# A change to a kernel

A Trainium2 kernel in raw Bass for eight cores. Each change is traced through the code before it is run; then its result is given, and at the end why.

## The inputs

From the reference program:

~~~python
kernel_name = 'mk_seq_postln_d1_jaxref_1024_094fe8'
~~~

The reference program's inputs, by name, type and shape, before any split over the cores:

~~~text
L0_attn_x: float32 [16, 2048, 1024]
L0_attn_in_proj_w: float32 [1024, 4096]
L0_attn_conv_w: float32 [2048, 1, 4]
L0_attn_conv_b: float32 [2048]
L0_attn_x_proj_w: float32 [2048, 96]
L0_attn_dt_proj_w: float32 [64, 2048]
L0_attn_dt_proj_b: float32 [2048]
L0_attn_A_log: float32 [2048, 16]
L0_attn_D: float32 [2048]
L0_attn_out_proj_w: float32 [2048, 1024]
L0_attn_fg_w: float32 [1024, 1024]
L0_attn_fg_b: float32 [1024]
L0_ffn_Wg: float32 [1024, 8]
L0_ffn_bg: float32 [8]
L0_ffn_We: float32 [1024, 1024]
L0_ffn_be: float32 [1024]
~~~

## The kernel

This version passes the check below. Parts that the changes do not touch are left out, as marked.

~~~python
import numpy as np
from contextlib import ExitStack
import concourse.bass as bass
import concourse.mybir as mybir
from concourse.ap import AP as RawAP
from concourse.bass_utils import run_bass_kernel_spmd
F32 = mybir.dt.float32
BF16 = mybir.dt.bfloat16
AF = mybir.ActivationFunctionType
ALU = mybir.AluOpType
D = 1024
DI = 2048
S = 2048
N = 16
DTR = 64
BLOC = 2
CS = 512
SH = 1024
NCORE = 8
NDC = DI // 128
NMC = D // 128
EPS = 1e-5
NIT = BLOC * (S // CS)
NG = 4
GN = N // NG
SEG = SH + 1
NSEG = BLOC * (S // SH)
NU = NSEG * NDC
def bcast(src_ap, parts, n):
    return RawAP(src_ap.tensor, src_ap.offset, [[0, parts], [1, n]])
def ap3(t, offset, dims):
    base = t[:, :]
    return RawAP(base.tensor, base.offset + offset, dims)
def wait(eng, sem, value):
    if value > 0:
        eng.wait_ge(sem, value)
class Chain:
    def __init__(self, eng, sem):
        self.eng, self.sem, self.n = eng, sem, 0
    def mark(self, ins):
        ins.then_inc(self.sem, 1)
        self.n += 1
    def settle(self):
        self.eng.wait_ge(self.sem, self.n)
def stage_c_order(k):
# ... lines 46 to 48 left out
    last = ["s0", "s1", "s2", "out"] if 2 <= k else []
# ... lines 50 to 57 left out
def build_nc():
    nc = bass.Bass("TRN2", target_bir_lowering=False)
    x_fm = nc.dram_tensor("x_fm", [BLOC, D, S], F32, kind="ExternalInput").ap()
    w_in = nc.dram_tensor("w_in", [D, 2 * DI], F32, kind="ExternalInput").ap()
    w_xp = nc.dram_tensor("w_xp", [DI, 96], F32, kind="ExternalInput").ap()
    w_dt = nc.dram_tensor("w_dt", [DTR, DI], F32, kind="ExternalInput").ap()
    w_out = nc.dram_tensor("w_out", [DI, D], F32, kind="ExternalInput").ap()
    w_fg = nc.dram_tensor("w_fg", [D, D], F32, kind="ExternalInput").ap()
    w_wg = nc.dram_tensor("w_wg", [D, 8], F32, kind="ExternalInput").ap()
    w_we = nc.dram_tensor("w_we", [D, D], F32, kind="ExternalInput").ap()
    conv_w = nc.dram_tensor("conv_w", [DI, 4], F32, kind="ExternalInput").ap()
    conv_b = nc.dram_tensor("conv_b", [DI], F32, kind="ExternalInput").ap()
    dt_b = nc.dram_tensor("dt_b", [DI], F32, kind="ExternalInput").ap()
    a_log = nc.dram_tensor("a_log", [DI, N], F32, kind="ExternalInput").ap()
    d_vec = nc.dram_tensor("d_vec", [DI], F32, kind="ExternalInput").ap()
    fg_b = nc.dram_tensor("fg_b", [D], F32, kind="ExternalInput").ap()
    bg = nc.dram_tensor("bg", [8], F32, kind="ExternalInput").ap()
    be = nc.dram_tensor("be", [D], F32, kind="ExternalInput").ap()
    out_fm = nc.dram_tensor("out_fm", [BLOC, D, S], F32,
                            kind="ExternalOutput").ap()
    u_hbm = nc.dram_tensor("u_hbm", [BLOC, NDC, 128, S], BF16, kind="Internal").ap()
    z_hbm = nc.dram_tensor("z_hbm", [BLOC, NDC, 128, S], BF16, kind="Internal").ap()
    y_hbm = nc.dram_tensor("y_hbm", [BLOC, NDC, 128, S], BF16, kind="Internal").ap()
    xdblb_hbm = nc.dram_tensor("xdblb_hbm", [32, BLOC * S], BF16, kind="Internal").ap()
    ident_hbm = nc.dram_tensor("ident_hbm", [128, 128], BF16, kind="Internal").ap()
    with ExitStack() as top:
        block = top.enter_context(nc.Block())
        def sem(name):
            return top.enter_context(nc.semaphore(name))
        def sb(name, shape, dt=F32, stack=top):
            return stack.enter_context(nc.sbuf_tensor(name, shape, dt))
        def ps(name, shape, stack=top):
            return stack.enter_context(nc.psum_tensor(name, shape, F32))
        warena = sb("warena", [128, 32832], BF16)
# ... lines 92 to 95 left out
        ident = sb("ident", [128, 128], BF16)
        ab = ExitStack()
        wxp = sb("wxp", [128, NDC * 96], BF16, ab)
        wdt = sb("wdt", [64, DI], BF16, ab)
        xdbl_b = sb("xdbl_b", [96, BLOC * S], BF16, ab)
        acol = sb("acol", [128, NDC * N], F32, ab)
        cw = sb("cw", [128, NDC * 4], F32, ab)
        cb = sb("cb", [128, NDC], F32, ab)
        dtbc = sb("dtbc", [128, NDC], F32, ab)
        dcol = sb("dcol", [128, NDC], F32, ab)
        hstate = sb("hstate", [128, NDC * N], F32, ab)
        def w_in_ap(kc, mc):
            return warena[:, kc * 4096 + mc * 128:kc * 4096 + (mc + 1) * 128]
        def w_out_ap(dc, mc):
            return warena[:, dc * 1024 + mc * 128:dc * 1024 + (mc + 1) * 128]
        def w_fg_ap(kc, mc):
            return warena[:, 16384 + kc * 1024 + mc * 128:
                          16384 + kc * 1024 + (mc + 1) * 128]
        def w_we_ap(kc, mc):
            return warena[:, 24576 + kc * 1024 + mc * 128:
                          24576 + kc * 1024 + (mc + 1) * 128]
        def w_wg_ap(kc):
            return warena[:, 32768 + kc * 8:32768 + (kc + 1) * 8]
        sa = ExitStack()
        wstage = sb("wstage", [128, 4096], F32, sa)
# ... lines 121 to 123 left out
        xs = [sb(f"xs{i}", [128, 8 * CS], F32, sa) for i in range(2)]
        xbb = [sb(f"xb{i}", [128, 8 * CS], BF16, sa) for i in range(2)]
# ... lines 126 to 130 left out
        xdbl = sb("xdbl", [96, BLOC * S], F32, sa)
        psA = [ps(f"psA{i}", [128, CS], sa) for i in range(4)]
        psX = ps("psX", [96, CS], sa)
        sa.close()
        st = ExitStack()
        dabg = [sb(f"dabg{i}", [128, GN * SEG], F32, st) for i in range(2)]
        dubg = sb("dubg", [128, GN * SEG], BF16, st)
        hbg = [sb(f"hbg{i}", [128, GN * SEG], BF16, st) for i in range(2)]
        prodg = [sb(f"prodg{i}", [128, GN * SH], BF16, st) for i in range(2)]
        dt32 = [sb(f"dt32{i}", [128, SH], F32, st) for i in range(2)]
        rawb = sb("rawb", [128, SH], F32, st)
        tmpb = sb("tmpb", [128, SH], F32, st)
        dub16 = [sb(f"dub16{i}", [128, SH], BF16, st) for i in range(2)]
        u_sb = [sb(f"usb{i}", [128, SH], BF16, st) for i in range(2)]
        z_sb = [sb(f"zsb{i}", [128, SH], BF16, st) for i in range(2)]
        y32 = sb("y32", [128, SH], F32, st)
        ybf = [sb(f"ybf{i}", [128, SH], BF16, st) for i in range(2)]
        psD = ps("psD", [128, SH], st)
        psY = ps("psY", [128, SH], st)
        st.close()
# ... lines 151 to 185 left out
        s_idld = sem("s_idld")
# ... lines 187 to 189 left out
        s_wdt = sem("s_wdt")
        s_vec = sem("s_vec")
# ... lines 192 to 203 left out
        s_xdbl = sem("s_xdbl")
        s_xdb = sem("s_xdb")
        s_bcst = sem("s_bcst")
        s_bc = sem("s_bc")
        s_uz = [sem("s_uz0"), sem("s_uz1")]
        s_dtmm = sem("s_dtmm")
        s_raw = sem("s_raw")
        s_min = sem("s_min")
        s_sp = sem("s_sp")
        s_dt = sem("s_dt")
        s_da = sem("s_da")
        s_scan = sem("s_scan")
        s_prod = sem("s_prod")
        s_ymm = sem("s_ymm")
        s_yd = sem("s_yd")
        s_y = sem("s_y")
        s_yst = [sem("s_yst0"), sem("s_yst1")]
        s_zero = sem("s_zero")
# ... lines 222 to 251 left out
        NST = 2 * NIT
        def sp_program(e):
# ... lines 254 to 257 left out
            e.dma_start(out=diag, in_=onebf[:, :],
                        allow_slow_non_contiguous=True).then_inc(s_iddg, 16)
            e.wait_ge(s_iddg, 16)
            e.dma_start(out=ident[:, :], in_=ident_hbm).then_inc(s_idld, 16)
            for kc in range(8):
                wait(e, s_wcast, kc)
# ... lines 264 to 268 left out
            e.wait_ge(s_wcast, 8)
            e.dma_start(out=wstage[0:64, 0:DI], in_=w_dt).then_inc(s_wdt, 16)
            for dc in range(NDC):
                d0, d1 = dc * 128, (dc + 1) * 128
                e.dma_start(out=alst[:, dc * 16:(dc + 1) * 16],
                            in_=a_log[d0:d1, :]).then_inc(s_vec, 16)
                e.dma_start(out=cw[:, dc * 4:(dc + 1) * 4],
                            in_=conv_w[d0:d1, :]).then_inc(s_vec, 16)
                e.dma_start(out=cb[:, dc:dc + 1],
                            in_=conv_b[d0:d1].unsqueeze(1)).then_inc(s_vec, 16)
                e.dma_start(out=dtbc[:, dc:dc + 1],
                            in_=dt_b[d0:d1].unsqueeze(1)).then_inc(s_vec, 16)
                e.dma_start(out=dcol[:, dc:dc + 1],
                            in_=d_vec[d0:d1].unsqueeze(1)).then_inc(s_vec, 16)
            for mc in range(NMC):
                m0, m1 = mc * 128, (mc + 1) * 128
                e.dma_start(out=fgbc[:, mc:mc + 1],
                            in_=fg_b[m0:m1].unsqueeze(1)).then_inc(s_vec2, 16)
                e.dma_start(out=bec[:, mc:mc + 1],
                            in_=be[m0:m1].unsqueeze(1)).then_inc(s_vec2, 16)
            e.dma_start(out=bgrep[:, :],
                        in_=bcast(bg.unsqueeze(0), 128, 8)).then_inc(s_vec2, 16)
            def load_x(it):
                b, sc = divmod(it, S // CS)
                par = it % 2
                xsb = xs[par][:, :]
                xfb = x_fm[b, :, sc * CS:sc * CS + CS]
                wait(e, s_xb, it - 1)
                e.dma_start(
                    out=RawAP(xsb.tensor, xsb.offset,
                              [[8 * CS, 128], [CS, 8], [1, CS]]),
                    in_=RawAP(xfb.tensor, xfb.offset,
                              [[S, 128], [128 * S, 8], [1, CS]])
                ).then_inc(s_x[par], 16)
# ... lines 303 to 328 left out
            e.wait_ge(s_xdb, 1)
            e.dma_start(out=xdblb_hbm[:, :], in_=xdbl_b[64:96, :]).then_inc(s_bcst, 16)
            e.wait_ge(s_bcst, 16)
            e.wait_ge(s_ust, 64 * NIT)
            e.wait_ge(s_zst, 64 * NIT)
            wab = warena[:, :]
            for seg in range(NSEG):
                b, sh = divmod(seg, S // SH)
                h0 = sh * SH
                col0 = b * S + h0
                e.wait_ge(s_in, 32 * NIT)
                wait(e, s_prod, NG * NDC * seg)
                for grp in range(4):
                    r0 = grp * 8
                    xh = xdblb_hbm[r0, col0:col0 + SH]
                    e.dma_start(
                        out=RawAP(wab.tensor, wab.offset + r0 * SH,
# ... lines 346 to 348 left out
                    ).then_inc(s_bc, 16)
                def load_uz(g):
                    dc, p = g % NDC, g % 2
                    wait(e, s_y, g - 1)
                    e.dma_start(out=u_sb[p][:, :],
                                in_=u_hbm[b, dc, :, h0:h0 + SH]).then_inc(s_uz[p], 16)
                    e.dma_start(out=z_sb[p][:, :],
                                in_=z_hbm[b, dc, :, h0:h0 + SH]).then_inc(s_uz[p], 16)
                load_uz(seg * NDC)
                for dc in range(NDC):
# ... lines 359 to 361 left out
                    e.wait_ge(s_y, g + 1)
                    e.dma_start(out=y_hbm[b, dc, :, h0:h0 + SH],
                                in_=ybf[g % 2][:, :]).then_inc(s_yst[g % 2], 16)
            for p in range(2):
                e.wait_ge(s_yst[p], 16 * (NU // 2))
            n = 0
            for dc in range(NDC):
# ... lines 369 to 418 left out
        def pe_program(e):
            for it in range(NIT):
# ... lines 421 to 423 left out
                for mc in range(32):
# ... lines 425 to 427 left out
                    if mc < 4 or mc >= 20:
                        wait(e, s_z, 16 * it + (mc - 19 if mc >= 20 else 0))
                    for kc in range(8):
                        mm = e.matmul(psA[mc % 4][:, :], w_in_ap(kc, mc),
                                      xbb[par][:, kc * CS:(kc + 1) * CS],
                                      start=(kc == 0), stop=(kc == 7))
                    mm.then_inc(s_in, 1)
                e.wait_ge(s_u, 16 * (it + 1))
                e.wait_ge(s_dvew, 1)
                wait(e, s_xdbl, it)
                for dc in range(NDC):
                    mm = e.matmul(psX[:, :], wxp[:, dc * 96:(dc + 1) * 96],
                                  ub[:, dc * CS:(dc + 1) * CS],
                                  start=(dc == 0), stop=(dc == NDC - 1))
                mm.then_inc(s_xp, 1)
            e.wait_ge(s_xdb, 1)
            e.wait_ge(s_z, 16 * NIT)
            e.wait_ge(s_idld, 16)
            def glue(g):
                seg, dc = divmod(g, NDC)
                col0 = seg * SH
                wait(e, s_raw, g)
                for hh in (0, 512):
                    mm = e.matmul(psD[:, hh:hh + 512],
                                  wdt[:, dc * 128:(dc + 1) * 128],
                                  xdbl_b[0:64, col0 + hh:col0 + hh + 512],
                                  start=True, stop=True)
                mm.then_inc(s_dtmm, 1)
            for seg in range(NSEG):
                glue(seg * NDC)
                for dc in range(NDC):
                    g = seg * NDC + dc
                    if dc + 1 < NDC:
                        glue(g + 1)
                    wait(e, s_yd, g)
                    for q in range(NG):
                        e.wait_ge(s_prod, g * NG + q + 1)
                        for j in range(GN):
                            for hh in (0, 512):
                                mm = e.matmul(psY[:, hh:hh + 512], ident[:, :],
                                              prodg[q % 2][:, j * SH + hh:
                                                           j * SH + hh + 512],
                                              start=(q == 0 and j == 0),
                                              stop=(q == NG - 1 and j == GN - 1))
                        mm.then_inc(s_ymm, 1)
            e.wait_ge(s_y, NU)
            e.wait_ge(s_k, 3)
            e.wait_ge(s_wc, NDC + 2 * NMC)
            pb = 0
            nstat = 0
            for k in range(NIT + 2):
                for kind, it, what in stage_c_order(k):
# ... lines 480 to 502 left out
                    elif what == "s0":
                        L = ln1[par]
# ... lines 505 to 558 left out
                    elif kind == "A" and what[0] == "e":
                        for mc in (what[1], what[1] + 1):
# ... lines 561 to 567 left out
                            for kc in range(NMC):
                                mm = e.matmul(psN[pp][:, :], w_we_ap(kc, mc),
                                              xlnb[:, kc * CS:(kc + 1) * CS],
                                              start=(kc == 0), stop=(kc == NMC - 1))
                            mm.then_inc(s_mme, 1)
        def act_program(e):
            own = Chain(e, s_act)
            e.wait_ge(s_vec, 16 * 5 * NDC)
            e.activation(out=acol[:, :], in_=alst[:, :],
                         func=AF.Exp).then_inc(s_aexp, 1)
            for it in range(NIT):
                for mc in range(32):
                    e.wait_ge(s_in, it * 32 + mc + 1)
                    if mc < 16:
                        xp = mc % 2
                        wait(e, s_conv, it * 16 + mc - 1)
                        e.activation(out=xi_pad[xp][:, 3:3 + CS], in_=psA[mc % 4][:, :],
                                     func=AF.Copy).then_inc(s_xi, 1)
                        for dc in ([mc - 1] if mc >= 1 else []) + ([15] if mc == 15 else []):
                            e.wait_ge(s_conv, it * 16 + dc + 1)
# ... lines 588 to 590 left out
                            e.activation(out=ub[:, dc * CS:(dc + 1) * CS],
                                         in_=cacc[dc % 2][:, :], func=AF.Silu,
                                         bias=cb[:, dc:dc + 1]).then_inc(s_u, 1)
                    else:
                        zc = mc - 16
                        if zc == 0:
                            wait(e, s_zst, 64 * it)
                        e.activation(out=z_all[:, zc * CS:(zc + 1) * CS],
                                     in_=psA[mc % 4][:, :],
                                     func=AF.Silu).then_inc(s_z, 1)
            e.wait_ge(s_xdb, 1)
            e.wait_ge(s_ust, 64 * NIT)
            e.wait_ge(s_zst, 64 * NIT)
            e.wait_ge(s_bcst, 16)
            e.wait_ge(s_zero, 2)
            def glue(g):
                dc = g % NDC
                e.wait_ge(s_dtmm, g + 1)
                wait(e, s_dt, g)
                e.activation(out=rawb[:, :], in_=psD[:, :], func=AF.Identity,
                             bias=dtbc[:, dc:dc + 1]).then_inc(s_raw, 1)
                e.wait_ge(s_min, g + 1)
                own.mark(e.activation(out=tmpb[:, :], in_=tmpb[:, :], func=AF.Exp))
                own.settle()
                e.activation(out=tmpb[:, :], in_=tmpb[:, :], func=AF.Ln,
                             bias=1.0).then_inc(s_sp, 1)
            def decays(g):
                dc, p = g % NDC, g % 2
                e.wait_ge(s_dt, g + 1)
                for q in range(NG):
                    wait(e, s_scan, g * NG + q - 1)
                    for j in range(GN):
                        n = q * GN + j
                        a = e.activation(
                            out=dabg[q % 2][:, j * SEG + 1:j * SEG + 1 + SH],
                            in_=dt32[p][:, :], func=AF.Exp,
                            scale=acol[:, dc * 16 + n:dc * 16 + n + 1])
                    a.then_inc(s_da, 1)
            for seg in range(NSEG):
                glue(seg * NDC)
                for dc in range(NDC):
                    g = seg * NDC + dc
                    if dc + 1 < NDC:
                        glue(g + 1)
                    decays(g)
            e.wait_ge(s_y, NU)
            e.wait_ge(s_vec2, 16 * (2 * NMC + 1))
            nstat = 0
            for k in range(NIT + 2):
                for kind, it, what in stage_c_order(k):
                    par = it % 2
                    if kind == "F" and what != "load":
# ... lines 643 to 646 left out
                        e.activation(out=fgb2[:, mh * CS:(mh + 1) * CS],
                                     in_=psF[pp][:, :], func=AF.Sigmoid,
                                     bias=fgbc[:, mc:mc + 1]).then_inc(s_fgm, 1)
                        e.activation(out=nfb[:, mh * CS:(mh + 1) * CS],
                                     in_=psN[pp][:, :],
# ... lines 652 to 665 left out
                    elif what == "sm1":
                        e.wait_ge(s_lg, it + 1)
                        e.activation(out=lgt[:, :], in_=lgt[:, :],
                                     func=AF.Exp).then_inc(s_ex, 1)
        def dve_program(e):
            own = Chain(e, s_dve)
            e.memset(ones32[:, :], 1.0).then_inc(s_const, 1)
            e.memset(ident[:, :], 0.0).then_inc(s_const, 1)
            e.memset(onebf[:, :], 1.0).then_inc(s_const, 1)
            for kc in range(8):
                e.wait_ge(s_win, 16 * (kc + 1))
                e.tensor_copy(warena[:, kc * 4096:(kc + 1) * 4096],
                              wstage[:, :]).then_inc(s_wcast, 1)
            e.wait_ge(s_wxp, 16 * NDC)
            e.tensor_copy(wxp[:, :], vstage[:, :]).then_inc(s_dvew, 1)
            e.wait_ge(s_wdt, 16)
            own.mark(e.tensor_copy(wdt[:, :], wstage[0:64, 0:DI]))
# ... lines 683 to 685 left out
            e.wait_ge(s_vec, 16 * 5 * NDC)
            for it in range(NIT):
# ... lines 688 to 694 left out
                e.tensor_copy(xbb[par][:, :], xs[par][:, :]).then_inc(s_xb, 1)
# ... lines 696 to 717 left out
                e.tensor_copy(xdbl[:, it * CS:(it + 1) * CS],
                              psX[:, :]).then_inc(s_xdbl, 1)
            e.wait_ge(s_xdbl, NIT)
            e.tensor_copy(xdbl_b[:, :], xdbl[:, :]).then_inc(s_xdb, 1)
            e.wait_ge(s_bcst, 16)
            e.wait_ge(s_ust, 64 * NIT)
            e.wait_ge(s_zst, 64 * NIT)
            e.memset(dabg[0][:, :], 0.0).then_inc(s_zero, 1)
            e.memset(dabg[1][:, :], 0.0).then_inc(s_zero, 1)
            def glue(g):
                p = g % 2
                e.wait_ge(s_raw, g + 1)
                e.tensor_scalar(tmpb[:, :], rawb[:, :], 30.0, None,
                                ALU.min).then_inc(s_min, 1)
                e.wait_ge(s_sp, g + 1)
                e.tensor_max(dt32[p][:, :], tmpb[:, :], rawb[:, :]).then_inc(s_dt, 1)
                e.wait_ge(s_uz[p], 32 * (g // 2 + 1))
                e.wait_ge(s_dt, g + 1)
                own.mark(e.tensor_tensor(dub16[p][:, :], dt32[p][:, :], u_sb[p][:, :],
                                         ALU.mult))
            def group(g, q):
                seg, dc = divmod(g, NDC)
                sh = seg % (S // SH)
                i, n0, gp, p = g * NG + q, q * GN, q % 2, g % 2
                icols = ap3(dubg, 0, [[GN * SEG, 128], [SEG, GN], [1, 1]])
                hcols = hstate[:, dc * 16 + n0:dc * 16 + n0 + GN]
                if sh == 0:
                    own.mark(e.memset(icols, 0.0))
                else:
                    own.mark(e.tensor_copy(icols, hcols))
                own.settle()
                own.mark(e.tensor_tensor(
                    ap3(dubg, 1, [[GN * SEG, 128], [SEG, GN], [1, SH]]),
                    ap3(dub16[p], 0, [[SH, 128], [0, GN], [1, SH]]),
                    ap3(warena, n0 * SH, [[32832, 128], [SH, GN], [1, SH]]),
                    ALU.mult))
                own.settle()
                e.wait_ge(s_da, i + 1)
                e.tensor_tensor_scan(hbg[gp][:, :], dabg[gp][:, :], dubg[:, :], 0.0,
                                     ALU.mult, ALU.add).then_inc(s_scan, 1)
                e.wait_ge(s_scan, i + 1)
                if sh == 0:
                    own.mark(e.tensor_copy(
                        hcols, ap3(hbg[gp], SH, [[GN * SEG, 128], [SEG, GN], [1, 1]])))
                    own.settle()
                wait(e, s_ymm, i - 1)
                e.tensor_tensor(
                    ap3(prodg[gp], 0, [[GN * SH, 128], [SH, GN], [1, SH]]),
                    ap3(hbg[gp], 1, [[GN * SEG, 128], [SEG, GN], [1, SH]]),
                    ap3(warena, 16384 + n0 * SH, [[32832, 128], [SH, GN], [1, SH]]),
                    ALU.mult).then_inc(s_prod, 1)
            for seg in range(NSEG):
                e.wait_ge(s_bc, 64 * (seg + 1))
                glue(seg * NDC)
                for dc in range(NDC):
                    g = seg * NDC + dc
                    p = g % 2
                    if dc + 1 < NDC:
                        glue(g + 1)
                    own.settle()
                    for q in range(NG):
                        group(g, q)
                    e.wait_ge(s_ymm, NG * (g + 1))
                    e.scalar_tensor_tensor(y32[:, :], u_sb[p][:, :],
                                           dcol[:, dc:dc + 1], psY[:, :],
                                           ALU.mult, ALU.add).then_inc(s_yd, 1)
                    e.wait_ge(s_yd, g + 1)
                    wait(e, s_yst[p], 16 * (g // 2))
                    e.tensor_tensor(ybf[p][:, :], y32[:, :], z_sb[p][:, :],
                                    ALU.mult).then_inc(s_y, 1)
            for p in range(2):
                e.wait_ge(s_yst[p], 16 * (NU // 2))
            e.wait_ge(s_ymm, NG * NU)
            e.wait_ge(s_da, NG * NU)
# ... lines 792 to 812 left out
            for k in range(NIT + 2):
                for kind, it, what in stage_c_order(k):
                    par = it % 2
                    L = ln1[par]
# ... lines 817 to 921 left out
_NC_CACHE = []
# ... lines 923 to 941 left out
        dt_b=np.ascontiguousarray(L0_attn_dt_proj_b, dtype=np.float32),
# ... lines 943 to 959 left out
~~~

## The check

Each version is built for the chip and then run in the instruction-level simulator with its race detector on. The run must end, and the outputs must be finite and agree with the reference within bounds. A version can fail by a data race, a semaphore race, a deadlock, NaN or inf, wrong values, a read of memory that it has not written, or a refusal by the build. The simulator fills memory that was never written with NaN and refuses most reads of bytes that still belong to an earlier tile. The race detector takes semaphore waits and drains, with what follows from them, as order. Queue order serves between TensorE's matmuls and transposes, except in the row-tile case below; on another engine it does not order a compute instruction's write after an earlier compute instruction's read, whatever the distance. It also counts as data races, when nothing orders them, two engines on one PSUM bank and 32-partition quadrant, reads included; two matmuls from different row tiles of one tiling mode into one bank and quadrant; and two Pool instructions in which different Q7 cores both read or both write the same 16 partitions, the cores being counted from each operand's start partition. A wait on an engine's compute instruction covers its earlier compute instructions. Most reads of SBUF or PSUM bytes last written under another tensor's name are refused, padding included.

## Change 1, to the kernel above

~~~diff
--- before.py
+++ after.py
@@ -23,9 +23,13 @@
 NIT = BLOC * (S // CS)
 NG = 4
 GN = N // NG
-SEG = SH + 1
+NTB = SH // 128
 NSEG = BLOC * (S // SH)
 NU = NSEG * NDC
+PPU = 4
+BTD = 1
+LAG = 6
+FIN = 8
 def bcast(src_ap, parts, n):
     return RawAP(src_ap.tensor, src_ap.offset, [[0, parts], [1, n]])
 def ap3(t, offset, dims):
@@ -96,12 +100,13 @@
         ident = sb("ident", [128, 128], BF16)
         ab = ExitStack()
         wxp = sb("wxp", [128, NDC * 96], BF16, ab)
-        wdt = sb("wdt", [64, DI], BF16, ab)
+        wdt = sb("wdt", [DTR + 2, DI], BF16, ab)
+        dtx = sb("dtx", [DTR + 2, BLOC * S], BF16, ab)
         xdbl_b = sb("xdbl_b", [96, BLOC * S], BF16, ab)
+        diagd = sb("diagd", [128, NDC * 256], BF16, ab)
         acol = sb("acol", [128, NDC * N], F32, ab)
         cw = sb("cw", [128, NDC * 4], F32, ab)
         cb = sb("cb", [128, NDC], F32, ab)
-        dtbc = sb("dtbc", [128, NDC], F32, ab)
         dcol = sb("dcol", [128, NDC], F32, ab)
         hstate = sb("hstate", [128, NDC * N], F32, ab)
         def w_in_ap(kc, mc):
@@ -121,6 +126,8 @@
         vstage = sb("vstage", [128, NDC * 96], F32, sa)
         alst = sb("alst", [128, NDC * N], F32, sa)
         onebf = sb("onebf", [128, 1], BF16, sa)
+        dhi = sb("dhi", [128, NDC], BF16, sa)
+        dlo = sb("dlo", [128, NDC], BF16, sa)
         xs = [sb(f"xs{i}", [128, 8 * CS], F32, sa) for i in range(2)]
         xbb = [sb(f"xb{i}", [128, 8 * CS], BF16, sa) for i in range(2)]
         ub = sb("ub0", [128, NDC * CS], BF16, sa)
@@ -128,25 +135,24 @@
         xi_pad = [sb(f"xi_pad{i}", [128, CS + 3], BF16, sa) for i in range(2)]
         cacc = [sb(f"cacc{i}", [128, CS], BF16, sa) for i in range(2)]
         tailsb = sb("tailsb", [128, NDC * 3], BF16, sa)
-        xdbl = sb("xdbl", [96, BLOC * S], F32, sa)
         psA = [ps(f"psA{i}", [128, CS], sa) for i in range(4)]
         psX = ps("psX", [96, CS], sa)
         sa.close()
         st = ExitStack()
-        dabg = [sb(f"dabg{i}", [128, GN * SEG], F32, st) for i in range(2)]
-        dubg = sb("dubg", [128, GN * SEG], BF16, st)
-        hbg = [sb(f"hbg{i}", [128, GN * SEG], BF16, st) for i in range(2)]
-        prodg = [sb(f"prodg{i}", [128, GN * SH], BF16, st) for i in range(2)]
+        da = [sb(f"da{i}", [128, SH], F32, st) for i in range(3)]
+        bt = sb("bt", [128, NTB * N], BF16, st)
+        hb = [sb(f"hb{i}", [128, GN * SH], BF16, st) for i in range(2)]
+        prod = [sb(f"prod{i}", [128, GN * SH], BF16, st) for i in range(2)]
         dt32 = [sb(f"dt32{i}", [128, SH], F32, st) for i in range(2)]
-        rawb = sb("rawb", [128, SH], F32, st)
-        tmpb = sb("tmpb", [128, SH], F32, st)
-        dub16 = [sb(f"dub16{i}", [128, SH], BF16, st) for i in range(2)]
+        spx = sb("spx", [128, SH], F32, st)
+        du = sb("du", [128, SH], BF16, st)
+        dut = [sb(f"dut{i}", [128, NTB * 128], BF16, st) for i in range(2)]
         u_sb = [sb(f"usb{i}", [128, SH], BF16, st) for i in range(2)]
         z_sb = [sb(f"zsb{i}", [128, SH], BF16, st) for i in range(2)]
-        y32 = sb("y32", [128, SH], F32, st)
         ybf = [sb(f"ybf{i}", [128, SH], BF16, st) for i in range(2)]
         psD = ps("psD", [128, SH], st)
         psY = ps("psY", [128, SH], st)
+        psb = [ps(f"psb{i}", [128, SH], st) for i in range(2)]
         st.close()
         ab.close()
         sc_ = ExitStack()
@@ -202,23 +208,28 @@
         s_zst = sem("s_zst")
         s_xp = sem("s_xp")
         s_xdbl = sem("s_xdbl")
-        s_xdb = sem("s_xdb")
         s_bcst = sem("s_bcst")
-        s_bc = sem("s_bc")
+        s_dtlo = sem("s_dtlo")
+        s_lo = sem("s_lo")
+        s_diagd = sem("s_diagd")
+        s_bt = sem("s_bt")
+        s_crep = sem("s_crep")
+        s_diag = sem("s_diag")
         s_uz = [sem("s_uz0"), sem("s_uz1")]
         s_dtmm = sem("s_dtmm")
-        s_raw = sem("s_raw")
-        s_min = sem("s_min")
         s_sp = sem("s_sp")
         s_dt = sem("s_dt")
+        s_du = sem("s_du")
+        s_dut = [sem("s_dut0"), sem("s_dut1")]
+        s_bmm = sem("s_bmm")
         s_da = sem("s_da")
         s_scan = sem("s_scan")
+        s_hst = sem("s_hst")
         s_prod = sem("s_prod")
         s_ymm = sem("s_ymm")
-        s_yd = sem("s_yd")
+        s_ygrp = sem("s_ygrp")
         s_y = sem("s_y")
         s_yst = [sem("s_yst0"), sem("s_yst1")]
-        s_zero = sem("s_zero")
         s_wl = sem("s_wl")
         s_wc = sem("s_wc")
         s_k = sem("s_k")
@@ -268,6 +279,9 @@
                             in_=w_xp[dc * 128:(dc + 1) * 128, :]).then_inc(s_wxp, 16)
             e.wait_ge(s_wcast, 8)
             e.dma_start(out=wstage[0:64, 0:DI], in_=w_dt).then_inc(s_wdt, 16)
+            e.dma_start(out=wstage[64:65, 0:DI], in_=dt_b.unsqueeze(0)).then_inc(s_wdt, 16)
+            e.wait_ge(s_dtlo, 1)
+            e.dma_start(out=wdt[65:66, :], in_=xbb[1][64:65, 0:DI]).then_inc(s_lo, 16)
             for dc in range(NDC):
                 d0, d1 = dc * 128, (dc + 1) * 128
                 e.dma_start(out=alst[:, dc * 16:(dc + 1) * 16],
@@ -276,8 +290,6 @@
                             in_=conv_w[d0:d1, :]).then_inc(s_vec, 16)
                 e.dma_start(out=cb[:, dc:dc + 1],
                             in_=conv_b[d0:d1].unsqueeze(1)).then_inc(s_vec, 16)
-                e.dma_start(out=dtbc[:, dc:dc + 1],
-                            in_=dt_b[d0:d1].unsqueeze(1)).then_inc(s_vec, 16)
                 e.dma_start(out=dcol[:, dc:dc + 1],
                             in_=d_vec[d0:d1].unsqueeze(1)).then_inc(s_vec, 16)
             for mc in range(NMC):
@@ -326,7 +338,7 @@
                         in_=RawAP(zab.tensor, zab.offset + d0 * CS,
                                   [[NDC * CS, 128], [CS, 4], [1, CS]])
                     ).then_inc(s_zst, 16)
-            e.wait_ge(s_xdb, 1)
+            e.wait_ge(s_xdbl, NIT)
             e.dma_start(out=xdblb_hbm[:, :], in_=xdbl_b[64:96, :]).then_inc(s_bcst, 16)
             e.wait_ge(s_bcst, 16)
             e.wait_ge(s_ust, 64 * NIT)
@@ -337,16 +349,19 @@
                 h0 = sh * SH
                 col0 = b * S + h0
                 e.wait_ge(s_in, 32 * NIT)
-                wait(e, s_prod, NG * NDC * seg)
-                for grp in range(4):
-                    r0 = grp * 8
-                    xh = xdblb_hbm[r0, col0:col0 + SH]
+                wait(e, s_diag, 4 * seg)
+                e.dma_start_transpose(
+                    out=ap3(bt, 0, [[NTB * N, 128], [N, NTB], [1, N]]),
+                    in_=xdblb_hbm[0:N, col0:col0 + SH]).then_inc(s_bt, 16)
+                wait(e, s_prod, PPU * NDC * seg)
+                for grp in range(2):
+                    xh = xdblb_hbm[N + 8 * grp, col0:col0 + SH]
                     e.dma_start(
-                        out=RawAP(wab.tensor, wab.offset + r0 * SH,
+                        out=RawAP(wab.tensor, wab.offset + 16384 + grp * 8 * SH,
                                   [[32832, 128], [SH, 8], [1, SH]]),
                         in_=RawAP(xh.tensor, xh.offset,
                                   [[0, 128], [BLOC * S, 8], [1, SH]])
-                    ).then_inc(s_bc, 16)
+                    ).then_inc(s_crep, 16)
                 def load_uz(g):
                     dc, p = g % NDC, g % 2
                     wait(e, s_y, g - 1)
@@ -354,14 +369,25 @@
                                 in_=u_hbm[b, dc, :, h0:h0 + SH]).then_inc(s_uz[p], 16)
                     e.dma_start(out=z_sb[p][:, :],
                                 in_=z_hbm[b, dc, :, h0:h0 + SH]).then_inc(s_uz[p], 16)
+                def store_y(g):
+                    e.wait_ge(s_y, g + 1)
+                    e.dma_start(out=y_hbm[b, g % NDC, :, h0:h0 + SH],
+                                in_=ybf[g % 2][:, :]).then_inc(s_yst[g % 2], 16)
+                def turn_du(g):
+                    p = g % 2
+                    e.wait_ge(s_du, g + 1)
+                    wait(e, s_bmm, N * (g - 1))
+                    e.dma_start_transpose(
+                        out=ap3(dut[p], 0, [[NTB * 128, 128], [128, NTB], [1, 128]]),
+                        in_=du[:, :]).then_inc(s_dut[p], 16)
                 load_uz(seg * NDC)
+                turn_du(seg * NDC)
                 for dc in range(NDC):
                     g = seg * NDC + dc
                     if dc + 1 < NDC:
                         load_uz(g + 1)
-                    e.wait_ge(s_y, g + 1)
-                    e.dma_start(out=y_hbm[b, dc, :, h0:h0 + SH],
-                                in_=ybf[g % 2][:, :]).then_inc(s_yst[g % 2], 16)
+                        turn_du(g + 1)
+                    store_y(g)
             for p in range(2):
                 e.wait_ge(s_yst[p], 16 * (NU // 2))
             n = 0
@@ -440,36 +466,68 @@
                                   ub[:, dc * CS:(dc + 1) * CS],
                                   start=(dc == 0), stop=(dc == NDC - 1))
                 mm.then_inc(s_xp, 1)
-            e.wait_ge(s_xdb, 1)
+            e.wait_ge(s_xdbl, NIT)
             e.wait_ge(s_z, 16 * NIT)
             e.wait_ge(s_idld, 16)
+            e.wait_ge(s_lo, 16)
+            e.wait_ge(s_diagd, 2)
             def glue(g):
                 seg, dc = divmod(g, NDC)
                 col0 = seg * SH
-                wait(e, s_raw, g)
+                wait(e, s_dt, g)
                 for hh in (0, 512):
                     mm = e.matmul(psD[:, hh:hh + 512],
                                   wdt[:, dc * 128:(dc + 1) * 128],
-                                  xdbl_b[0:64, col0 + hh:col0 + hh + 512],
+                                  dtx[:, col0 + hh:col0 + hh + 512],
                                   start=True, stop=True)
                 mm.then_inc(s_dtmm, 1)
+            def drive(i):
+                g, n = divmod(i, N)
+                seg = g // NDC
+                if n == 0:
+                    e.wait_ge(s_dut[g % 2], 16 * (g // 2 + 1))
+                if n % 4 == 0 and g % NDC == 0:
+                    e.wait_ge(s_diag, 4 * seg + n // 4 + 1)
+                wait(e, s_scan, i - 1)
+                for tb in range(NTB):
+                    mm = e.matmul(psb[i % 2][:, tb * 128:(tb + 1) * 128],
+                                  dut[g % 2][:, tb * 128:(tb + 1) * 128],
+                                  warena[:, (n * NTB + tb) * 128:(n * NTB + tb + 1) * 128],
+                                  start=True, stop=True)
+                mm.then_inc(s_bmm, 1)
+            def gather(i):
+                g, n = divmod(i, N)
+                if n == 0:
+                    wait(e, s_y, g)
+                if n % GN == 0:
+                    e.wait_ge(s_prod, i // GN + 1)
+                for hh in (0, 512):
+                    mm = e.matmul(psY[:, hh:hh + 512], ident[:, :],
+                                  prod[(i // GN) % 2][:, (n % GN) * SH + hh:
+                                                      (n % GN) * SH + hh + 512],
+                                  start=(n == 0), stop=False)
+                mm.then_inc(s_ymm, 1)
+                if n == N - 1:
+                    dc = g % NDC
+                    for part in range(2):
+                        for hh in (0, 512):
+                            mm = e.matmul(psY[:, hh:hh + 512],
+                                          diagd[:, dc * 256 + part * 128:
+                                                dc * 256 + part * 128 + 128],
+                                          u_sb[g % 2][:, hh:hh + 512],
+                                          start=False, stop=(part == 1),
+                                          skip_group_check=True)
+                    mm.then_inc(s_ygrp, 1)
             for seg in range(NSEG):
+                first, last = seg * NDC * N, (seg + 1) * NDC * N
                 glue(seg * NDC)
-                for dc in range(NDC):
-                    g = seg * NDC + dc
-                    if dc + 1 < NDC:
-                        glue(g + 1)
-                    wait(e, s_yd, g)
-                    for q in range(NG):
-                        e.wait_ge(s_prod, g * NG + q + 1)
-                        for j in range(GN):
-                            for hh in (0, 512):
-                                mm = e.matmul(psY[:, hh:hh + 512], ident[:, :],
-                                              prodg[q % 2][:, j * SH + hh:
-                                                           j * SH + hh + 512],
-                                              start=(q == 0 and j == 0),
-                                              stop=(q == NG - 1 and j == GN - 1))
-                        mm.then_inc(s_ymm, 1)
+                for i in range(first, last + LAG):
+                    if i < last:
+                        if i % N == 8 and i // N + 1 < (seg + 1) * NDC:
+                            glue(i // N + 1)
+                        drive(i)
+                    if i - LAG >= first:
+                        gather(i - LAG)
             e.wait_ge(s_y, NU)
             e.wait_ge(s_k, 3)
             e.wait_ge(s_wc, NDC + 2 * NMC)
@@ -572,7 +630,7 @@
                             mm.then_inc(s_mme, 1)
         def act_program(e):
             own = Chain(e, s_act)
-            e.wait_ge(s_vec, 16 * 5 * NDC)
+            e.wait_ge(s_vec, 16 * 4 * NDC)
             e.activation(out=acol[:, :], in_=alst[:, :],
                          func=AF.Exp).then_inc(s_aexp, 1)
             for it in range(NIT):
@@ -598,41 +656,41 @@
                         e.activation(out=z_all[:, zc * CS:(zc + 1) * CS],
                                      in_=psA[mc % 4][:, :],
                                      func=AF.Silu).then_inc(s_z, 1)
-            e.wait_ge(s_xdb, 1)
+            e.wait_ge(s_xdbl, NIT)
             e.wait_ge(s_ust, 64 * NIT)
             e.wait_ge(s_zst, 64 * NIT)
             e.wait_ge(s_bcst, 16)
-            e.wait_ge(s_zero, 2)
             def glue(g):
-                dc = g % NDC
                 e.wait_ge(s_dtmm, g + 1)
                 wait(e, s_dt, g)
-                e.activation(out=rawb[:, :], in_=psD[:, :], func=AF.Identity,
-                             bias=dtbc[:, dc:dc + 1]).then_inc(s_raw, 1)
-                e.wait_ge(s_min, g + 1)
-                own.mark(e.activation(out=tmpb[:, :], in_=tmpb[:, :], func=AF.Exp))
+                own.mark(e.activation(out=spx[:, :], in_=psD[:, :], func=AF.Exp))
                 own.settle()
-                e.activation(out=tmpb[:, :], in_=tmpb[:, :], func=AF.Ln,
+                e.activation(out=spx[:, :], in_=spx[:, :], func=AF.Ln,
                              bias=1.0).then_inc(s_sp, 1)
-            def decays(g):
-                dc, p = g % NDC, g % 2
-                e.wait_ge(s_dt, g + 1)
-                for q in range(NG):
-                    wait(e, s_scan, g * NG + q - 1)
-                    for j in range(GN):
-                        n = q * GN + j
-                        a = e.activation(
-                            out=dabg[q % 2][:, j * SEG + 1:j * SEG + 1 + SH],
-                            in_=dt32[p][:, :], func=AF.Exp,
-                            scale=acol[:, dc * 16 + n:dc * 16 + n + 1])
-                    a.then_inc(s_da, 1)
             for seg in range(NSEG):
+                sh = seg % (S // SH)
                 glue(seg * NDC)
                 for dc in range(NDC):
                     g = seg * NDC + dc
-                    if dc + 1 < NDC:
-                        glue(g + 1)
-                    decays(g)
+                    e.wait_ge(s_dt, g + 1)
+                    for n in range(N):
+                        i = g * N + n
+                        wait(e, s_scan, i - 2)
+                        e.activation(out=da[i % 3][:, :], in_=dt32[g % 2][:, :],
+                                     func=AF.Exp,
+                                     scale=acol[:, dc * 16 + n:dc * 16 + n + 1]
+                                     ).then_inc(s_da, 1)
+                        if n == 8 and dc + 1 < NDC:
+                            glue(g + 1)
+                        if sh == 0 and (n % GN == 3 and n > 3 or n == N - 1):
+                            for q in ([n // GN - 1] if n < N - 1 else [2, 3]):
+                                Q = g * NG + q
+                                e.wait_ge(s_scan, Q * GN + GN)
+                                e.activation(
+                                    out=hstate[:, dc * 16 + q * GN:dc * 16 + (q + 1) * GN],
+                                    in_=ap3(hb[Q % 2], SH - 1,
+                                            [[GN * SH, 128], [SH, GN], [1, 1]]),
+                                    func=AF.Copy).then_inc(s_hst, 1)
             e.wait_ge(s_y, NU)
             e.wait_ge(s_vec2, 16 * (2 * NMC + 1))
             nstat = 0
@@ -678,12 +736,28 @@
                               wstage[:, :]).then_inc(s_wcast, 1)
             e.wait_ge(s_wxp, 16 * NDC)
             e.tensor_copy(wxp[:, :], vstage[:, :]).then_inc(s_dvew, 1)
-            e.wait_ge(s_wdt, 16)
-            own.mark(e.tensor_copy(wdt[:, :], wstage[0:64, 0:DI]))
+            e.wait_ge(s_wdt, 32)
+            own.mark(e.tensor_copy(wdt[0:64, :], wstage[0:64, 0:DI]))
+            own.mark(e.tensor_copy(wdt[64:65, :], wstage[64:65, 0:DI]))
+            own.settle()
+            e.tensor_tensor(xbb[1][64:65, 0:DI], wstage[64:65, 0:DI], wdt[64:65, :],
+                            ALU.subtract).then_inc(s_dtlo, 1)
+            own.mark(e.memset(dtx[64:66, :], 1.0))
             e.wait_ge(s_aexp, 1)
             own.mark(e.tensor_scalar_mul(acol[:, :], acol[:, :], -1.0))
             own.settle()
-            e.wait_ge(s_vec, 16 * 5 * NDC)
+            e.wait_ge(s_vec, 16 * 4 * NDC)
+            own.mark(e.tensor_copy(dhi[:, :], dcol[:, :]))
+            own.settle()
+            own.mark(e.tensor_tensor(dlo[:, :], dcol[:, :], dhi[:, :], ALU.subtract))
+            own.settle()
+            e.wait_ge(s_idld, 16)
+            for part, half in enumerate((dhi, dlo)):
+                e.tensor_tensor(
+                    ap3(diagd, part * 128, [[NDC * 256, 128], [256, NDC], [1, 128]]),
+                    ap3(ident, 0, [[128, 128], [0, NDC], [1, 128]]),
+                    ap3(half, 0, [[NDC, 128], [1, NDC], [0, 128]]),
+                    ALU.mult).then_inc(s_diagd, 1)
             for it in range(NIT):
                 b, sc = divmod(it, S // CS)
                 s0, par = sc * CS, it % 2
@@ -692,6 +766,8 @@
                     own.settle()
                 e.wait_ge(s_x[par], 16 * (it // 2 + 1))
                 wait(e, s_in, 32 * (it - 1))
+                if it == 1:
+                    e.wait_ge(s_lo, 16)
                 e.tensor_copy(xbb[par][:, :], xs[par][:, :]).then_inc(s_xb, 1)
                 for dc in range(NDC):
                     xp = dc % 2
@@ -715,80 +791,83 @@
                             own.mark(t)
                     t.then_inc(s_conv, 1)
                 e.wait_ge(s_xp, it + 1)
-                e.tensor_copy(xdbl[:, it * CS:(it + 1) * CS],
-                              psX[:, :]).then_inc(s_xdbl, 1)
-            e.wait_ge(s_xdbl, NIT)
-            e.tensor_copy(xdbl_b[:, :], xdbl[:, :]).then_inc(s_xdb, 1)
+                e.tensor_copy(dtx[0:DTR, it * CS:(it + 1) * CS],
+                              psX[0:DTR, :])
+                e.tensor_copy(xdbl_b[DTR:96, it * CS:(it + 1) * CS],
+                              psX[DTR:96, :]).then_inc(s_xdbl, 1)
             e.wait_ge(s_bcst, 16)
             e.wait_ge(s_ust, 64 * NIT)
             e.wait_ge(s_zst, 64 * NIT)
-            e.memset(dabg[0][:, :], 0.0).then_inc(s_zero, 1)
-            e.memset(dabg[1][:, :], 0.0).then_inc(s_zero, 1)
             def glue(g):
                 p = g % 2
-                e.wait_ge(s_raw, g + 1)
-                e.tensor_scalar(tmpb[:, :], rawb[:, :], 30.0, None,
-                                ALU.min).then_inc(s_min, 1)
                 e.wait_ge(s_sp, g + 1)
-                e.tensor_max(dt32[p][:, :], tmpb[:, :], rawb[:, :]).then_inc(s_dt, 1)
+                wait(e, s_da, N * (g - 1))
+                e.scalar_tensor_tensor(dt32[p][:, :], spx[:, :], 30.0, psD[:, :],
+                                       ALU.min, ALU.max).then_inc(s_dt, 1)
                 e.wait_ge(s_uz[p], 32 * (g // 2 + 1))
+                if g > 0:
+                    e.wait_ge(s_dut[1 - p], 16 * ((g + 1) // 2))
                 e.wait_ge(s_dt, g + 1)
-                own.mark(e.tensor_tensor(dub16[p][:, :], dt32[p][:, :], u_sb[p][:, :],
-                                         ALU.mult))
-            def group(g, q):
-                seg, dc = divmod(g, NDC)
-                sh = seg % (S // SH)
-                i, n0, gp, p = g * NG + q, q * GN, q % 2, g % 2
-                icols = ap3(dubg, 0, [[GN * SEG, 128], [SEG, GN], [1, 1]])
-                hcols = hstate[:, dc * 16 + n0:dc * 16 + n0 + GN]
-                if sh == 0:
-                    own.mark(e.memset(icols, 0.0))
-                else:
-                    own.mark(e.tensor_copy(icols, hcols))
-                own.settle()
-                own.mark(e.tensor_tensor(
-                    ap3(dubg, 1, [[GN * SEG, 128], [SEG, GN], [1, SH]]),
-                    ap3(dub16[p], 0, [[SH, 128], [0, GN], [1, SH]]),
-                    ap3(warena, n0 * SH, [[32832, 128], [SH, GN], [1, SH]]),
-                    ALU.mult))
-                own.settle()
-                e.wait_ge(s_da, i + 1)
-                e.tensor_tensor_scan(hbg[gp][:, :], dabg[gp][:, :], dubg[:, :], 0.0,
-                                     ALU.mult, ALU.add).then_inc(s_scan, 1)
-                e.wait_ge(s_scan, i + 1)
-                if sh == 0:
-                    own.mark(e.tensor_copy(
-                        hcols, ap3(hbg[gp], SH, [[GN * SEG, 128], [SEG, GN], [1, 1]])))
-                    own.settle()
-                wait(e, s_ymm, i - 1)
+                e.tensor_tensor(du[:, :], dt32[p][:, :], u_sb[p][:, :],
+                                ALU.mult).then_inc(s_du, 1)
+            def finish(g):
+                p = g % 2
+                e.wait_ge(s_ygrp, g + 1)
+                wait(e, s_yst[p], 16 * (g // 2))
+                e.tensor_tensor(ybf[p][:, :], psY[:, :], z_sb[p][:, :],
+                                ALU.mult).then_inc(s_y, 1)
+            def weigh(Q):
+                n0 = (Q % NG) * GN
+                if Q % NG == 0 and Q // NG % NDC == 0:
+                    e.wait_ge(s_crep, 32 * (Q // NG // NDC + 1))
+                e.wait_ge(s_scan, (Q + 1) * GN)
+                wait(e, s_ymm, GN * (Q - 1))
                 e.tensor_tensor(
-                    ap3(prodg[gp], 0, [[GN * SH, 128], [SH, GN], [1, SH]]),
-                    ap3(hbg[gp], 1, [[GN * SEG, 128], [SEG, GN], [1, SH]]),
-                    ap3(warena, 16384 + n0 * SH, [[32832, 128], [SH, GN], [1, SH]]),
+                    prod[Q % 2][:, :], hb[Q % 2][:, :],
+                    warena[:, 16384 + n0 * SH:16384 + (n0 + GN) * SH],
                     ALU.mult).then_inc(s_prod, 1)
             for seg in range(NSEG):
-                e.wait_ge(s_bc, 64 * (seg + 1))
+                b, sh = divmod(seg, S // SH)
+                e.wait_ge(s_bt, 16 * BTD * (seg + 1))
+                wait(e, s_bmm, seg * NDC * N)
+                for q in range(NG):
+                    e.tensor_tensor(
+                        ap3(warena, q * GN * NTB * 128,
+                            [[32832, 128], [NTB * 128, GN], [128, NTB], [1, 128]]),
+                        ap3(ident, 0, [[128, 128], [0, GN], [0, NTB], [1, 128]]),
+                        ap3(bt, q * GN, [[NTB * N, 128], [1, GN], [N, NTB], [0, 128]]),
+                        ALU.mult).then_inc(s_diag, 1)
                 glue(seg * NDC)
                 for dc in range(NDC):
                     g = seg * NDC + dc
-                    p = g % 2
-                    if dc + 1 < NDC:
-                        glue(g + 1)
-                    own.settle()
-                    for q in range(NG):
-                        group(g, q)
-                    e.wait_ge(s_ymm, NG * (g + 1))
-                    e.scalar_tensor_tensor(y32[:, :], u_sb[p][:, :],
-                                           dcol[:, dc:dc + 1], psY[:, :],
-                                           ALU.mult, ALU.add).then_inc(s_yd, 1)
-                    e.wait_ge(s_yd, g + 1)
-                    wait(e, s_yst[p], 16 * (g // 2))
-                    e.tensor_tensor(ybf[p][:, :], y32[:, :], z_sb[p][:, :],
-                                    ALU.mult).then_inc(s_y, 1)
+                    if sh == 1:
+                        e.wait_ge(s_hst, (b + 1) * NDC * NG)
+                    for n in range(N):
+                        i = g * N + n
+                        Q = i // GN
+                        if n == 12 and dc + 1 < NDC:
+                            glue(g + 1)
+                        if n % GN == 0:
+                            wait(e, s_prod, Q - 1)
+                            if sh == 0:
+                                wait(e, s_hst, b * NDC * NG + dc * NG + n // GN - 1)
+                        e.wait_ge(s_bmm, i + 1)
+                        e.wait_ge(s_da, i + 1)
+                        col = dc * 16 + n
+                        e.tensor_tensor_scan(
+                            hb[Q % 2][:, (n % GN) * SH:(n % GN + 1) * SH],
+                            da[i % 3][:, :], psb[i % 2][:, :],
+                            hstate[:, col:col + 1] if sh else 0.0,
+                            ALU.mult, ALU.add).then_inc(s_scan, 1)
+                        if n % GN == GN - 1:
+                            weigh(Q)
+                        if n == FIN and dc > 0:
+                            finish(g - 1)
+                finish(seg * NDC + NDC - 1)
             for p in range(2):
                 e.wait_ge(s_yst[p], 16 * (NU // 2))
-            e.wait_ge(s_ymm, NG * NU)
-            e.wait_ge(s_da, NG * NU)
+            e.wait_ge(s_ymm, N * NU)
+            e.wait_ge(s_da, N * NU)
             n = 0
             for dc in range(NDC):
                 e.wait_ge(s_wl, 16 * (n + 1))
~~~

### Trace

1. Hunks in order.
- Constants: `SEG` goes; `NTB=8`, `PPU=4`, `BTD=1`, `LAG=6`, `FIN=8` arrive.
- SBUF and PSUM: `wdt` grows to 66 rows. `dtx`, `diagd`, `dhi`, `dlo`, three `da`, `bt`, `hb`, `prod`, `spx`, `du`, `dut` and `psb` are new. `dtbc`, `xdbl`, `rawb`, `tmpb` and `y32` go.
- Semaphores: `s_xdb`, `s_bc`, `s_raw`, `s_min`, `s_yd`, `s_zero` go; `s_lo`, `s_bt`, `s_diag`, `s_dut`, `s_bmm`, `s_hst`, `s_ygrp` and others arrive.
- SP: bias rows, transposes into `bt` and `dut`, and C replicas only.
- PE: `drive` and `gather`, pipelined by `LAG`.
- ACT: exp/ln glue, one decay per n, and copies into `hstate`.
- DVE: bias split, D diagonals, B diagonals, per-n scans, `weigh`, and `finish` delayed to `n == FIN`.

2. Space. The scan phase holds `psD` in banks 0-1, `psY` in 2-3 and two `psb` in 4-7: exactly eight 2 KiB banks per partition. In SBUF the scan phase's removed buffers outweigh its new ones, so there is no added pressure in that phase.

3. Setup: are rows 64 and 65 written before PE reads them? `wdt[64:65, :]` is a DVE copy, after which `own.settle()` precedes the subtraction into `xbb[1]`. SP waits on `s_dtlo` and sends that row to `wdt[65:66, :]`. PE has `e.wait_ge(s_lo, 16)`. Row 64 of the staging tile arrives under `s_wdt`, which reaches 32 after two DMAs, as awaited. DVE waits on `s_lo` at `it == 1`, before reusing `xbb[1]`. The vector loads are now four per dc, 16*4*16, in both waits. Rows 64-65 of `dtx` are set to one before any `s_xdbl` mark, and PE waits for `s_xdbl` to reach NIT.

4. Does removing DVE's own `s_xdbl` wait expose the aliased scan buffers? SP waits `s_xdbl` NIT and only then sends the DMA that raises `s_bcst`. DVE waits on `s_bcst`, so its own early reads are ordered through SP. ACT and PE wait on `s_xdbl` directly, and PE's `s_z` wait covers ACT's reads of `psA`.

5. Operands. `scalar_tensor_tensor` takes `spx` from SBUF and `psD` from PSUM. The scan takes `da` and `psb`, and `finish` takes `psY` and `z_sb`: one PSUM tensor input each, which is the limit the Trainium skill's PSUM page gives. The transposes move bf16 into SBUF, all from SP, so there is one transposing stream, as the DMA page demands. The B-diagonal patterns have three free dims, with zero steps only on inputs.

6. Arithmetic. `dut[t, tb, c]` against diag(B) gives du[c, t]·B[n, t] in `psb`. C sits at 16384 + n*1024, which is what `weigh` reads. The product with D comes from the high and low diagonals applied to `u_sb`. All three agree with the old formula.

7. Rings in seg 0. `drive(i)` waits for `s_scan` at i-1, so scan i-2 has released `psb[i%2]`. ACT waits for `s_scan` at i-2, so scan i-3 has released `da[i%3]`. `weigh(Q)` waits for `s_ymm` 4(Q-1), so `prod[Q%2]` has been read. A scan entering Q waits for `s_prod` Q-1 and `s_hst`. With Q=2 the latter is 1, raised by ACT at n=7 after `s_scan` 4. These rings show no race.

8. First group on PE by hand. At iteration 6, `drive(6)` needs `s_scan` 5, then `gather(0)` needs `s_prod` 1, which `weigh(0)` raises after scan 3. At iteration 8 `glue(1)` needs `s_dt` 1, already raised. ACT's `glue(1)` follows its n=8 decay, and DVE's `glue(1)` precedes scan 12. SP's `turn_du(1)` then raises `s_dut[1]`, which `drive(16)` awaits. At iteration 21, `gather(15)` raises `s_ygrp` to 1. All of this can proceed.

9. Next comes iteration 22: `drive(22)` and then `gather(16)`, where g=1 and n=0, so `wait(e, s_y, g)` waits for `s_y >= 1`. Who raises it? Only `finish`, through its `.then_inc(s_y, 1)`. On DVE `finish(0)` is reached by `if n == FIN and dc > 0: finish(g - 1)` with g=1 and n=8, after scan i=24. The other call, `finish(seg * NDC + NDC - 1)`, is for g=15 and lies later still.

10. Can DVE reach scan 24? Before each scan it executes `e.wait_ge(s_bmm, i + 1)`. PE has issued drives 0 through 22, so `s_bmm` stops at 23. Scan 22 can run; scan 23 needs 24. `drive(23)` is in PE iteration 23, behind the blocked `gather(16)` on the same in-order instruction stream. PE therefore waits on `s_y`, which needs DVE past scan 24, while DVE waits on `s_bmm`, which needs PE past `gather(16)`.

11. Is there any escape? LAG=6 lets PE run only to drive g*16+6 before the gather that needs `finish(g-1)`. DVE must pass scan g*16+8 before calling it, two drives beyond. `wait` skips only non-positive values, and the value here is 1. ACT and SP raise neither semaphore. No timing alters these counts, so the cycle closes at the first group boundary on every schedule.

12. Remaining places. SP would also be stuck in `store_y(0)` at `s_y` 1, a consequence rather than a cause. `load_uz(g)` waits for `s_y` g-1, covering PE's reads of `u_sb` and DVE's of `z_sb`. `turn_du` waits for `s_bmm` 16(g-1), covering `dut[p]`. At segment changes, `s_diag` 4*seg guards `bt`, `s_bmm` guards the B diagonals, and `s_prod` 64*seg guards the C replicas. Parts of `act_program` and `stage_c_order` are left out; they belong to other phases and cannot raise `s_y` in time, since ACT's later part waits for `s_y` at NU itself.

13. Weighing: the build limits and the earlier phases show no fault, and no unordered access was found before the stall. The certain failure is the PE/DVE cycle between `gather(16)` and scan 23. The forecast is a deadlock in the scan phase, just after group 0.

Verdict before the run: it deadlocks (chance of passing: 3 in 100).

### Result

The version deadlocked.

~~~text
DeadlockException: Deadlock detected!
simulate(): machine quiescent with 5 timeline(s) still parked — deadlock:
  Core 0: PE waits for DVE, DVE waits for PE.
  Core 0: PE is stuck at I-3699 (EventSemaphore, just before kernel.py:505): s_y (Sem145) is 0 and must be >= 1. DVE I-24281 (TensorTensor, kernel.py:817) would add 1, but comes 12 instructions after I-24269, where DVE is stuck; 63 more instructions would add to it.
  Core 0: DVE is stuck at I-24269 (EventSemaphore, just before kernel.py:857): s_bmm (Sem138) is 23 and must be >= 24. PE I-3711 (Matmult, kernel.py:493) would add 1, but comes 12 instructions after I-3699, where PE is stuck; 1000 more instructions would add to it.
  Core 0: PL is stuck at I-30172 (EventSemaphore): barrier_Pool_Activation_PE_DVE_SP_gather (Sem96) is 0 and must be >= 4. ACT I-30163 (Drain, just after kernel.py:722) would add 1, but comes 2958 instructions after I-19577, where ACT is stuck; 3 more instructions would add to it.
  Core 0: SP is stuck at I-280 (EventSemaphore, just before kernel.py:374): s_y (Sem145) is 0 and must be >= 1. DVE I-24281 (TensorTensor, kernel.py:817) would add 1, but comes 12 instructions after I-24269, where DVE is stuck; 63 more instructions would add to it.
  Core 0: ACT is stuck at I-19577 (EventSemaphore, just before kernel.py:666): s_dtmm (Sem132) is 2 and must be >= 3. PE I-3716 (Matmult, kernel.py:479) would add 1, but comes 17 instructions after I-3699, where PE is stuck; 61 more instructions would add to it.
~~~

## Why change 1 failed

Another version passed the same check. Against the failing version:

~~~diff
--- before.py
+++ after.py
@@ -28,8 +28,9 @@
 NU = NSEG * NDC
 PPU = 4
 BTD = 1
+SKIP = False
 LAG = 6
-FIN = 8
+FIN = LAG
 def bcast(src_ap, parts, n):
     return RawAP(src_ap.tensor, src_ap.offset, [[0, parts], [1, n]])
 def ap3(t, offset, dims):
@@ -516,7 +517,7 @@
                                                 dc * 256 + part * 128 + 128],
                                           u_sb[g % 2][:, hh:hh + 512],
                                           start=False, stop=(part == 1),
-                                          skip_group_check=True)
+                                          skip_group_check=SKIP)
                     mm.then_inc(s_ygrp, 1)
             for seg in range(NSEG):
                 first, last = seg * NDC * N, (seg + 1) * NDC * N
~~~

PE and DVE wait for each other at the first group boundary. In PE iteration 22 the loop runs `drive(22)` and then `gather(16)`, where `wait(e, s_y, g)` needs `s_y` 1. Only `finish` raises `s_y`. DVE reaches `finish(0)` through `if n == FIN and dc > 0`, with `FIN = 8`, so after scan 16 + 8 = 24. Every scan first executes `e.wait_ge(s_bmm, i + 1)`. Drives 0 to 22 give 23, so scan 22 runs and scan 23 needs 24, which `drive(23)` would add behind the blocked gather. The message shows exactly these: `s_y` 0 against 1 at I-3699, `s_bmm` 23 against 24 at I-24269. SP and ACT are stuck as a consequence.

`FIN = LAG` puts `finish(0)` after scan 22, whose drive PE issues before `gather(16)`; `s_ygrp` 1 comes from `gather(15)` in iteration 21. This cures the cycle. The diff's other change, `skip_group_check=SKIP` with `SKIP = False`, alters no wait and no semaphore count, so it plays no part in the cycle. The rule is the code's own: with these in-order streams `FIN` may not exceed `LAG`.

A chip would hang too (not run): the counts depend on no timing. The Trainium skill's tensor-engine page says matmuls start and complete in program order and only LDWEIGHTS is pulled ahead.

The trace in hindsight. The forecast was right, and by the true cause. Steps 9 to 11 decided it: `gather(16)` needs `s_y` 1, `finish(0)` follows scan 24, and `s_bmm` stops at 23. The recounts agree with the message, as does step 12's SP stall in `store_y(0)` at `s_y` 1. ACT's stall at `s_dtmm` 3 fits `glue(2)`, which PE issues in iteration 24. The pass of the version with `FIN = LAG` shows that the simulator accepts the rings, aliasing and operands of steps 2 to 8, which that repair leaves alone. Step 12 names the left-out parts of `act_program` and `stage_c_order`, but its conclusion uses only the printed wait for `s_y` at NU.

To carry over. When one engine's loop is software-pipelined with a lag and another engine defers a release to a later step, count at the first group boundary how many items the first engine has issued before its blocking wait, and check that the release needs no more than those.
